# adaLN transformer block: grouped sliding-window attention, rotary embedding, gated feed-forward

A Trainium2 kernel in raw Bass, and a series of changes to it. Each change is traced through the code, then its result is given.

The kernel computes modulation rows from the conditioning, normalises and modulates each tile of 128 rows, then runs attention by steps (one batch entry and one key/value head) and units (one query tile), and ends with the gated feed-forward. PE does the matmuls and transposes into PSUM tensors such as `pS`, `pTr`, `pAv`, `pOp` and `pXx`; ACT and the vector engine empty them, Pool does masking, gating and clears, and the sync queue issues most loads and stores. Most matmul operands are kept as a rounded part and a remainder, and `mm3` adds three of the four partial products. Each engine runs its own program, and explicit semaphore counts order every hand-over; `Frame.wait` turns a unit, job or weight index into a count, inside hardware loops through registers.

## The inputs

The reference program's inputs, by name, type and shape:

~~~text
L0_attn_x: float32 [2, 1024, 512]
L0_attn_wq: float32 [512, 4096]
L0_attn_wk: float32 [512, 1024]
L0_attn_wv: float32 [512, 1024]
L0_attn_wo: float32 [4096, 512]
L0_ffn_w12: float32 [1024, 512]
L0_ffn_b12: float32 [1024]
L0_ffn_w3: float32 [512, 512]
L0_ffn_b3: float32 [512]
L0_c: float32 [2, 512]
L0_wmod: float32 [512, 3072]
~~~

## The kernel

This version passes the check below. Parts that the changes do not touch are left out, as marked.

~~~python
from contextlib import ExitStack
import concourse.bass as bass
from concourse import mybir
P = 128
F32 = mybir.dt.float32
F32R = mybir.dt.float32r
U8 = mybir.dt.uint8
ALU = mybir.AluOpType
ACT = mybir.ActivationFunctionType
AX = mybir.AxisListType
EPS = 1e-5
MIN_GATE = 0.25
LOWEST = -3.4028234663852886e38
class Frame:
    def __init__(self, eng, s, regs=None, least=None):
        self.eng, self.s, self.regs, self.least, self.turn = eng, s, regs, least, 0
        if regs is not None:
            for per, reg in regs["base"].items():
                eng.reg_mul(reg, s, per)
    def wait(self, sem, per, k):
        if self.regs is None:
            if per * self.s + k > 0:
                self.eng.wait_ge(sem, per * self.s + k)
            return
        assert per * self.least + k > 0, (per, k)
        reg = self.regs["tmp"][self.turn % len(self.regs["tmp"])]
        self.turn += 1
        self.eng.reg_add(reg, self.regs["base"][per], k)
        self.eng.wait_ge(sem, reg)
    def stand(self):
        if self.regs is not None:
            self.eng.nop(nofuse=True)
def loop_registers(eng, name, pers):
    return {"base": {per: eng.alloc_register(f"{name}_x{per}") for per in pers},
            "tmp": [eng.alloc_register(f"{name}_t{i}") for i in range(8)]}
def adaln_block(nc, x, wq, wk, wv, wo, w12, b12, w3, b3, cond, wmod, cos, sin, x1_spill, out):
    B, SEQ, D = x.shape
    DH = cos.shape[0]
    NKV = wk.shape[1] // DH
    G = wq.shape[1] // DH // NKV
    M = w3.shape[0]
    KT = D // P
    NT = SEQ // P
    CH = 4
    CT = CH * P
    SCALE = float(DH) ** -0.5
    assert (B, NT, KT, G, DH, M, D) == (2, 8, 4, 4, 128, 512, 512)
    STEPS = B * NKV
    with ExitStack() as ctx:
        def sb(name, shape, dt):
            return ctx.enter_context(nc.sbuf_tensor(name, shape, dt))
        def sem(name):
            return ctx.enter_context(nc.semaphore(name))
        base = {}
        def sbr(name, shape, dt):
            base[name] = nc.sbuf_base
            return sb(name, shape, dt)
        def over(name, region, offset, shape, dt):
            return nc.alloc_sbuf_tensor_at(name, shape, dt, offset=base[region] + offset)
# ... lines 60 to 100 left out
        h_dram = [nc.dram_tensor(f"h_dram{i}", (P, 2, KT, SEQ), F32, kind="Internal").ap() for i in range(B)]
        g_dram = nc.dram_tensor("g_dram", (2, B, D), F32, kind="Internal").ap()
        x1a = over("x1a", "tab", 0, [P, CH, D], F32)
        x1b = over("x1b", "pm", 0, [P, CH, D], F32)
        pS = ctx.enter_context(nc.psum_tensor("pS", [P, 1024], F32))
        pTr, pAv, pOp, pXx, pP0, pP1 = (ctx.enter_context(nc.psum_tensor(n, [P, 512], F32))
# ... lines 107 to 132 left out
        s_spill = [sem(f"s_spill{i}") for i in range(NT)]
        x1_in = [sem(f"x1_in{i}") for i in range(2)]
        f_pe, f_silu, f_x4, f_hi, f_lo, f_out, f_gated, f_res, f_resb = (sem(n) for n in (
            "f_pe", "f_silu", "f_x4", "f_hi", "f_lo", "f_out", "f_gated", "f_res", "f_resb"))
        s_store = [sem(f"s_store{i}") for i in range(5)]
        ROW_BLOCK = [0, 1, 3, 4, 2, 5]
        row_banks = [bank[0:B, :] for bank in (pTr, pAv, pOp, pAv, pOp, pXx)]
        ln_banks = [pP0[:], pP1[:], pS[:, 0:512], pS[:, 512:1024], pTr[:], pAv[:], pXx[:], pTr[:]]
        def l_acted(L):
            return L if L else 1
        def window(a, hp):
            return 512 * a + 256 * hp
        def halves(first, step, width):
            return bass.AP(pS, first, [[1024, P], [512 + step, 2], [256, 2], [1, width]])
        def blocks(q, part):
            return q[:, part].rearrange("p h q -> p (h q)").rearrange("p (t h q) -> p t h q", t=2 * CH, h=G)
        block = ctx.enter_context(nc.Block())
        SLOT = {"K": 0, "Q0": 1, "Q1": 2, "Q2": 3, "Q3": 4, "V": 5}
        JOBS_OF_U = [("K", "Q0"), ("Q1",), ("Q2", "Q3"), ("V",)]
        PER_J, PER_U, PER_W, PER_R, PER_V = 12, NT, 10, 10, 2
        JB = 6
        def batch_of(s0):
            return s0 // NKV
        LN0, LN_TILES = 14, 8
        FFN_JOB = JB + PER_J * STEPS - 6
        xseq = [("fin", t) for t in range(B * NT)]
        xpos = {e: i for i, e in enumerate(xseq)}
        def x_arrived(eng, e):
            i = xpos[e]
            eng.wait_ge(x_in[i % 2], 16 * (i // 2 + 1))
        def ln_job(L):
            return FFN_JOB + 12 + L - NT
        def wmod_half(i, h):
            return wmod[h * 2 * P:(h + 1) * 2 * P, i * D:(i + 1) * D].rearrange("(k p) n -> p k n", p=P)
# ... lines 167 to 172 left out
        def ln_dst(L, part):
            if L < NT:
                return hT[:, part, :, L * P:(L + 1) * P]
            return qT[(L // 4) % 2][:, part, :, (L % 4) * P:(L % 4 + 1) * P]
# ... lines 177 to 182 left out
        def _(pe):
            def mm3(o, hi_l, lo_l, hi_r, lo_r, start, stop):
                nc.tensor.matmul(o, hi_l, hi_r, start=start, stop=False, skip_group_check=True)
                nc.tensor.matmul(o, hi_l, lo_r, start=False, stop=False, skip_group_check=True)
                return nc.tensor.matmul(o, lo_l, hi_r, start=False, stop=stop, skip_group_check=True)
# ... lines 188 to 196 left out
            def scores(f, u, b):
                t = u % NT
                f.wait(j_done, PER_J, JB - 1 + (6 if t >= CH else 0) + PER_J * (u // NT))
                f.wait(u_exp, PER_U, u)
                q = qT[t // CH]
                for a in range(2):
                    lo = 0 if t else P - 64 * a
                    ks = slice(t * P - P + 64 * a + lo, t * P + 64 * a + 64)
                    for hp in range(2):
                        at = window(a, hp)
                        q_hi, q_lo = (blocks(q, i)[:, 2 * (t % CH) + a, 2 * hp:2 * hp + 2, :].rearrange(
                            "p h q -> p (h q)") for i in range(2))
                        last = mm3(pS[:, at + lo:at + 192], q_hi, q_lo, kv[:, 0, 0, ks], kv[:, 1, 0, ks], True, True)
                last.then_inc(u_scores, 1)
            def p_times_v(f, u, b):
                t = u % NT
                f.wait(u_mask, PER_U, u + 1)
                f.wait(j_done, PER_J, JB + (6 if t >= CH else 0) + PER_J * (u // NT))
                for own in ((1, 0) if t else (0,)):
                    tt = t - own
                    v_hi, v_lo = (kv[:, i, 1, tt * P:(tt + 1) * P] for i in range(2))
                    last = mm3(pAv[:], v_hi, v_lo, pm[:, own, 0].rearrange("p h q -> p (h q)"),
                               pm[:, own, 1].rearrange("p h q -> p (h q)"), own == 1 or t == 0, own == 0)
                last.then_inc(u_av, 1)
            def out_proj(f, u):
                f.wait(u_olo, PER_U, u + 1)
                f.wait(w_lo, PER_W, 10 * (u // NT) + 10)
                f.wait(u_y, PER_U, u + 1)
                for h in range(G):
                    last = mm3(pOp[:], oT[:, 0, h], oT[:, 1, h], wos[:, 0, h], wos[:, 1, h], h == 0, h == G - 1)
                last.then_inc(u_op, 1)
            def bank_free(f, per, j, r=None):
                f.wait(j_act, per, j - 1)
                if r is None:
                    f.wait(j_done, per, j - 1)
# ... lines 232 to 257 left out
            def first_transpose(L):
# ... lines 259 to 261 left out
                if L == 6:
                    pe.wait_ge(s_modT, 1)
                if L == 7:
                    pe.wait_ge(l_act, l_acted(4))
# ... lines 266 to 268 left out
            def weight_transpose(i):
                j = FFN_JOB + i
                W = 10 * STEPS + i
# ... lines 272 to 290 left out
            def slot_late(f, u, b):
# ... lines 292 to 294 left out
                if u % NT == 7:
                    f.wait(h_act, 1, 1)
                if u == 3 and b == 0:
                    pe.wait_ge(s_gdve, 6)
                if u % CH == 3:
                    turn_v(f, JB + (6 if second else 0) + PER_J * js + SLOT["V"])
            def unit_step(f, u, b, jobs, late=lambda: None, prev=True, prev2=True):
                scores(f, u, b)
                if prev2:
                    p_times_v(f, u - 2, b if u >= 2 else b - 1)
                if prev:
                    trans(f, u - 1)
                jobs()
                if prev2:
                    out_proj(f, u - 2)
                late()
            def weight_pair(u, i):
                if u < NT - 1:
                    weight_transpose(4 * (u - CH) + i)
            def mod_row(r):
# ... lines 315 to 321 left out
                if r == 5:
                    pe.wait_ge(s_modT, 2)
                for k in range(KT):
                    if r < 2 and k % 2 == 0:
                        pe.wait_ge(s_wmk[r][k // 2], 16)
                    last = nc.tensor.matmul(row_banks[r], csil[:, k, :], wm[w][:, k, :],
                                            start=(k == 0), stop=(k == KT - 1))
                last.then_inc(s_row, 1)
            def mod_columns(kind):
                pe.wait_ge(s_rowc, kind + 1)
                if kind == 2:
                    pe.wait_ge(j_done, 6)
                for k in range(KT):
                    at = 8 * kind + 2 * k
                    last = nc.tensor.transpose(pXx[:, at:at + B], crow[:, kind % 2, k * P:(k + 1) * P], ident[0:B, 0:B])
                last.then_inc(s_mod, 1)
            pe.wait_ge(s_const, 5)
            pe.wait_ge(s_c, 16)
            nc.tensor.transpose(pXx[:, 0:B * KT], c8[:], ident[0:B * KT, 0:B * KT]).then_inc(s_cT, 1)
            pe.wait_ge(s_cdve, 3)
            mod_row(0)
# ... lines 343 to 373 left out
                def first_jobs(u):
                    if b == 0 and u == 0:
                        first_transpose(7)
                        mod_row(3)
                        mod_row(4)
                        pe.wait_ge(l_act, l_acted(7))
                        turn_v(f, SLOT["V"])
                        pe.wait_ge(l_chunk0, 8)
                    if b == 1 and u == 0:
                        pe.wait_ge(h_ld[1], 32)
                    slot_jobs(f, u, b)
# ... lines 385 to 417 left out
            def ff_up(i, between=lambda: None):
                c, mp = i // 4, i % 4
                if mp == 0 and c < 2:
                    pe.wait_ge(h_ld[c], 32 + 16 * c)
                elif mp == 0:
                    pe.wait_ge(j_done, ln_job(4 * c + 3) + 1)
                if i >= 2:
                    pe.wait_ge(f_silu, i - 1)
                    pe.wait_ge(f_x4, i - 1)
                banks = [pS[:, 0:512], pS[:, 512:1024]] if i % 2 == 0 else [pTr[:], pAv[:]]
                q = qT[c % 2]
                for part in range(2):
                    m = mp + 4 * part
                    for k in range(KT):
                        last = mm3(banks[part], hT[:, 0, k, m * P:(m + 1) * P], hT[:, 1, k, m * P:(m + 1) * P],
                                   q[:, 0, k, :], q[:, 1, k, :], k == 0, k == KT - 1)
                    if part == 0:
                        between()
                last.then_inc(f_pe, 1)
            def x4_of(c):
                return wos if c % 2 == 0 else kv[:].rearrange("p i a (m t) -> p i (a m) t", m=2)
            def ff_down(i):
# ... lines 440 to 443 left out
                elif i == 0:
                    pe.wait_ge(u_y, PER_U * STEPS + 1)
                o = [pOp, pXx][i % 2]
                x4 = x4_of(c)
                for m in range(4):
                    last = mm3(o[:], x4[:, 0, m, t * P:(t + 1) * P], x4[:, 1, m, t * P:(t + 1) * P],
                               wp[:, 0, m, :], wp[:, 1, m, :], m == 0, m == 3)
                last.then_inc(f_out, 1)
            fl = Frame(pe, STEPS)
            pe.wait_ge(j_done, FFN_JOB + 12)
            p_times_v(fl, -2, 1)
            trans(fl, -1)
            pe.wait_ge(u_exp, PER_U * STEPS)
            ff_up(0)
            out_proj(fl, -2)
            p_times_v(fl, -1, 1)
            def last_unit():
                out_proj(fl, -1)
                pe.wait_ge(u_olo, PER_U * STEPS)
            pe.wait_ge(u_plo, PER_U * STEPS)
            ff_up(1, last_unit)
            ff_up(2)
            ff_up(3)
            for i in range(4, 16):
                if i < 12:
                    ln_transpose(4 + i)
                ff_up(i)
                ff_down(i - 4)
            for i in range(12, 16):
                ff_down(i)
        @block.scalar
        def _(act):
            def split_weight(f, dst, W, slot):
                f.wait(w_in[slot], 32, 16 * (W // 5 + 1))
                nc.scalar.copy(dst, st[:, slot, :]).then_inc(w_hi, 1)
            def result_hi(f, u):
                f.wait(u_av, PER_U, u + 1)
                nc.scalar.copy(oT[:, 0].rearrange("p h q -> p (h q)"), pAv[:]).then_inc(u_ohi, 1)
            def p_hi(f, u):
                f.wait(u_trans, PER_U, u + 1)
                f.wait(u_mask, PER_U, u)
                nc.scalar.copy(pT[:, 0].rearrange("p h q -> p (h q)"), pTr[:]).then_inc(u_phi, 1)
            def exps(f, u):
                f.wait(u_nbias, PER_U, u + 1)
                f.wait(u_trans, PER_U, u - 1)
                for i in range(G):
                    at = window(i // 2, i % 2) + 64 * (i // 2)
                    last = nc.scalar.activation(pr[:, u % 2, i, :], pS[:, at:at + P], ACT.Exp,
                                                bias=nb[:, u % 2, i:i + 1], scale=SCALE,
                                                accum_out=sums[:, u % 2, i:i + 1])
                last.then_inc(u_exp, 1)
            def swap(f, j):
# ... lines 496 to 498 left out
                nc.scalar.copy(rB[0:64, r, :], pP[j % 2][64:128, :])
                nc.scalar.copy(rB[64:128, r, :], pP[j % 2][0:64, :]).then_inc(j_act, 1)
            def rope_hi(f, name, ch, j, r):
                f.wait(r_sum, PER_R, r)
                if name == "K":
                    dst, src = kv[:, 0, 0, ch * CT:(ch + 1) * CT], rA[:, j % 3, :]
                else:
                    dst = blocks(qT[ch], 0)[:, :, SLOT[name] - 1, :]
                    src = rA[:, j % 3, :].rearrange("p (t q) -> p t q", q=64)
                nc.scalar.copy(dst, src).then_inc(r_hi, 1)
            def v_copy(f, j):
                f.wait(j_pe, PER_J, j + 1)
                f.wait(j_done, PER_J, j - 2)
                nc.scalar.copy(rB[:, j % 3, :], pP[j % 2][:]).then_inc(j_act, 1)
            def v_hi(f, ch, v):
                f.wait(v_turn, PER_V, v)
                nc.scalar.copy(kv[:, 0, 1, ch * CT:(ch + 1) * CT], pXx[:]).then_inc(v_half, 1)
            def jobs_act(f, u, b, js=0):
                t = u % NT
                a = t < CH
                ch = 1 if a else 0
                jb = JB + (0 if a else 6) + PER_J * js
                rb = (5 if a else 10) + PER_R * js
                def sw(n):
                    swap(f, jb + SLOT[n])
                def hi(n):
                    rope_hi(f, n, ch, jb + SLOT[n], rb + SLOT[n] + 1)
                if t % CH == 0:
                    sw("K"), sw("Q0")
                elif t % CH == 1:
                    hi("K"), hi("Q0"), sw("Q1")
                elif t % CH == 2:
                    hi("Q1"), sw("Q2"), sw("Q3")
                else:
                    hi("Q2"), hi("Q3"), v_copy(f, jb + 5), v_hi(f, ch, PER_V * js + (2 if a else 3))
            def ln_act(L):
                j = ln_job(L)
                act.wait_ge(j_pe, j + 1)
                act.wait_ge(j_done, j - 2)
                for k in range(KT):
                    last = nc.scalar.activation(rA[:, j % 3, k * P:(k + 1) * P], pP[j % 2][:, k * P:(k + 1) * P],
                                                ACT.Identity, bias=modT[:, 2, k, 1:2], scale=modT[:, 3, k, 1:2])
                last.then_inc(j_act, 1)
                act.wait_ge(j_act, j + 1)
                nc.scalar.copy(ln_dst(L, 0), rA[:, j % 3, :].rearrange("p (k t) -> p k t", k=KT)).then_inc(l_hi, 1)
            def first_act(L):
                act.wait_ge(l_tr, L + 1)
                for k in range(KT):
                    last = nc.scalar.activation(y[:, L, k * P:(k + 1) * P], ln_banks[L][:, k * P:(k + 1) * P],
                                                ACT.Identity, bias=modT[:, 0, k, 0:1], scale=modT[:, 1, k, 0:1])
                last.then_inc(l_act, 1)
            def weight_tr_act(i):
                j = FFN_JOB + i
                act.wait_ge(j_pe, j + 1)
                dst = hT[:, 0, :, i * P:(i + 1) * P] if i < 8 else wp[:, 0, 0:4, (i - 8) * P:(i - 7) * P]
                last = nc.scalar.copy(dst, pP[j % 2][:].rearrange("p (k t) -> p k t", k=KT))
                last.then_inc(j_act, 1)
            def side_act(f, b):
                kind, of = (0, 1) if b == 0 else (2, 0)
                f.wait(h_tr, 1, 1)
                f.wait(h_store, 16, 16)
                for k in range(KT):
                    last = nc.scalar.activation(hm[:, k * P:(k + 1) * P], pXx[:, k * P:(k + 1) * P], ACT.Identity,
                                                bias=modT[:, kind, k, of:of + 1], scale=modT[:, kind + 1, k, of:of + 1])
                last.then_inc(h_act, 1)
                f.wait(h_act, 1, 1)
                nc.scalar.copy(hs[:, 0], hm[:].rearrange("p (k t) -> p k t", k=KT)).then_inc(h_hi, 1)
            def splits(f, u, b):
                for k, dst in weight_pieces(u):
                    if k >= 10:
                        f.wait(j_pe, PER_J, JB + k - 10 + 1)
                    split_weight(f, dst[0], k, k % 5)
            def unit_step(f, u, b, jobs, prev=True, prev2=True, split=True):
                if u == 2:
                    f.wait(u_scores, PER_U, u + 1)
                    splits(f, u, b)
                if prev2:
                    result_hi(f, u - 2)
                if prev:
                    p_hi(f, u - 1)
                exps(f, u)
                jobs()
                if split and u in (3, 4, 5):
                    splits(f, u, b)
            act.dma_start(c8[:], cond.rearrange("b (k p) -> (b k) p", p=P)).then_inc(s_c, 16)
            act.dma_start(wm[0][:, 2:4, :], wmod_half(0, 1)).then_inc(s_wmk[0][1], 16)
            act.wait_ge(s_cT, 1)
            nc.scalar.activation(cT[:, 0].rearrange("p b k -> p (b k)"), pXx[:, 0:B * KT], ACT.Exp, scale=-1.0
                                 ).then_inc(s_cact, 1)
            def row_copy(r, slot):
                act.wait_ge(s_row, r + 1)
                nc.scalar.copy(crow[:, slot, :], row_banks[r]).then_inc(s_rowc, 1)
            f0 = Frame(act, 0)
            row_copy(0, 0)
            split_weight(f0, wp[:, 0, 0, :], 0, 0)
            split_weight(f0, wp[:, 0, 1, :], 1, 1)
            row_copy(1, 1)
            act.wait_ge(s_modT, 1)
            for L in (0, 2, 3):
                first_act(L)
            split_weight(f0, wp[:, 0, 2, :], 2, 2)
            for name in SLOT:
                j = SLOT[name]
                if name == "V":
                    v_copy(f0, j)
                else:
                    swap(f0, j)
                if j:
                    rope_hi(f0, list(SLOT)[j - 1], 0, j - 1, j)
                if j < 3:
                    split_weight(f0, wp[:, 0, j + 3, :], j + 3, (j + 3) % 5)
            first_act(4)
            first_act(5)
            row_copy(2, 0)
            first_act(6)
            regs = loop_registers(act, "act", (PER_J, PER_U, PER_W, PER_V, 32, 1, 16))
            for b in range(B):
                s0 = b * NKV
                f = Frame(act, s0)
                def first_jobs(u):
                    if b == 0 and u == 1:
                        act.wait_ge(s_row, 5)
                    if b == 0 and u == 0:
                        first_act(7)
                        row_copy(3, 1)
                        v_hi(f, 0, 1)
                    jobs_act(f, u, b)
                for u in range(2):
                    unit_step(f, u, b, lambda: first_jobs(u), prev=s0 > 0 or u > 0, prev2=s0 > 0)
                if b == 0:
                    act.wait_ge(s_row, 6)
                else:
                    act.wait_ge(s_modT, 2)
                with nc.scalar.Fori(s0, s0 + NKV - 1) as s:
                    f = Frame(act, s, regs, s0)
                    for u in range(2, NT + 2):
                        unit_step(f, u, b, lambda: jobs_act(f, u, b, js=u // NT))
                        if u == 6:
                            side_act(f, b)
                f = Frame(act, s0 + NKV - 1)
                for u in range(2, NT):
                    def jobs():
                        if b == 0 or u < CH:
                            jobs_act(f, u, b)
                        elif u < NT - 1:
                            weight_tr_act(4 * (u - CH)), weight_tr_act(4 * (u - CH) + 1)
                    unit_step(f, u, b, jobs, split=b == 0)
                    if u == 6:
                        side_act(f, b)
                    if b == 1 and CH <= u < NT - 1:
                        weight_tr_act(4 * (u - CH) + 2), weight_tr_act(4 * (u - CH) + 3)
            fl = Frame(act, STEPS)
            result_hi(fl, -2)
            p_hi(fl, -1)
            result_hi(fl, -1)
            def ff_act(i):
                c, mp = i // 4, i % 4
                act.wait_ge(f_pe, i + 1)
                if i >= 2:
                    act.wait_ge(f_x4, i - 1)
                bank = pS[:, 0:512] if i % 2 == 0 else pTr[:]
                nc.scalar.activation(pr[:, i % 2].rearrange("p h q -> p (h q)"), bank, ACT.Silu,
                                     bias=b12T[:, mp:mp + 1]).then_inc(f_silu, 1)
                act.wait_ge(f_x4, i + 1)
                if c >= 2 and mp == 0:
                    act.wait_ge(f_out, 4 * (c - 1))
                if c == 0 and mp == 0:
                    act.wait_ge(u_op, PER_U * STEPS)
                x4 = wos if c % 2 == 0 else kv[:].rearrange("p i a (m t) -> p i (a m) t", m=2)
                nc.scalar.copy(x4[:, 0, mp, :], rB[:, i % 3, :]).then_inc(f_hi, 1)
            act.wait_ge(s_b12, 16)
            for i in range(16):
                if 4 <= i < 12:
                    ln_act(4 + i)
                ff_act(i)
        @block.vector
        def _(dve):
            def result_lo(f, u):
                f.wait(u_ohi, PER_U, u + 1)
                nc.vector.tensor_tensor(oT[:, 1].rearrange("p h q -> p (h q)"), pAv[:],
                                        oT[:, 0].rearrange("p h q -> p (h q)"), ALU.subtract).then_inc(u_olo, 1)
            def p_lo(f, u):
                f.wait(u_phi, PER_U, u + 1)
                nc.vector.tensor_tensor(pT[:, 1].rearrange("p h q -> p (h q)"), pTr[:],
                                        pT[:, 0].rearrange("p h q -> p (h q)"), ALU.subtract).then_inc(u_plo, 1)
            def merge(f, u):
                f.wait(u_scores, PER_U, u + 1)
                f.stand()
                if u % NT == 0:
                    nc.vector.memset(pS[:, 0:512].rearrange("p (h k) -> p h k", h=2)[:, :, 0:P], LOWEST)
                    nc.vector.memset(pS[:, 512:1024].rearrange("p (h k) -> p h k", h=2)[:, :, 0:64], LOWEST
                                     ).then_inc(u_fill, 1)
                    f.wait(u_fill, 1, u // NT + 1)
# ... lines 692 to 695 left out
                nc.vector.tensor_reduce(mx[:, u % 2, :].rearrange("p (a h) -> p a h", a=2), halves(0, 64, P),
                                        AX.X, ALU.max, negate=True).then_inc(u_max, 1)
                f.wait(u_max, PER_U, u + 1)
                nc.vector.tensor_scalar(nb[:, u % 2, :], mx[:, u % 2, :], SCALE, None, ALU.mult
                                        ).then_inc(u_nbias, 1)
            def recip(f, u):
                f.wait(u_exp, PER_U, u + 1)
                nc.vector.reciprocal(rs[:, u % 2, :], sums[:, u % 2, :]).then_inc(u_rsum, 1)
            def rope_cos(f, ch, j):
                f.wait(j_act, PER_J, j + 1)
                f.wait(j_done, PER_J, j - 2)
                nc.vector.tensor_tensor(rA[:, j % 3, :], pP[j % 2][:], tab[:, 0, ch * CT:(ch + 1) * CT],
                                        ALU.mult).then_inc(r_cos, 1)
# ... lines 709 to 713 left out
            def rope_lo(f, name, ch, j, r):
# ... lines 715 to 718 left out
                else:
                    src = rA[:, j % 3, :].rearrange("p (t q) -> p t q", q=64)
                    dst, hi = (blocks(qT[ch], i)[:, :, SLOT[name] - 1, :] for i in (1, 0))
                nc.vector.tensor_tensor(dst, src, hi, ALU.subtract).then_inc(j_done, 1)
            def v_lo(f, ch, v):
                f.wait(v_half, PER_V, v)
                nc.vector.tensor_tensor(kv[:, 1, 1, ch * CT:(ch + 1) * CT], pXx[:],
                                        kv[:, 0, 1, ch * CT:(ch + 1) * CT], ALU.subtract).then_inc(j_done, 1)
            def add_y(f, u, b):
                t = u % NT
                f.wait(u_op, PER_U, u + 1)
                dve.wait_ge(s_zero, NKV - 1 + (NT if b else 0))
                nc.vector.tensor_tensor(y[:, t, :], y[:, t, :], pOp[:], ALU.add).then_inc(u_y, 1)
            def jobs_dve(f, u, b, mid, js=0):
                t = u % NT
# ... lines 734 to 737 left out
                def cos_(n):
                    rope_cos(f, ch, jb + SLOT[n])
                def sum_(n):
                    rope_sum(f, jb + SLOT[n], rb + SLOT[n] + 1)
                def lo(n):
                    rope_lo(f, n, ch, jb + SLOT[n], rb + SLOT[n] + 1)
# ... lines 744 to 751 left out
            def late_dve(f, u, js=0):
                if u % CH == 3:
                    a = u % NT < CH
                    v_lo(f, 1 if a else 0, PER_V * js + (2 if a else 3))
            def ln_stats(L):
                src = y[:, L % NT, :]
                if L < NT:
                    dve.wait_ge(x0_in[L], 16)
                else:
                    dve.wait_ge(s_fin, L + 1)
                nc.vector.bn_stats(stat[:, L % 2, :], src).then_inc(l_stat, 1)
                dve.wait_ge(l_stat, 2 * L + 1)
                nc.vector.bn_aggr(mv[:, L % 2, 0:2], stat[:, L % 2, :]).then_inc(l_stat, 1)
                dve.wait_ge(l_stat, 2 * L + 2)
                nc.vector.tensor_scalar(mv[:, L % 2, 2:3], mv[:, L % 2, 1:2], EPS, None, ALU.add
                                        ).then_inc(l_var, 1)
            def ln_apply(L):
                dve.wait_ge(l_rstd, L + 1)
                if L >= NT + 2:
                    dve.wait_ge(j_pe, ln_job(L - 2) + 1)
                src = y[:, L % NT, :]
                nc.vector.tensor_scalar(src if L < NT else xh[:, L % 2, :], src, mv[:, L % 2, 0:1], mv[:, L % 2, 3:4],
                                        ALU.subtract, ALU.mult).then_inc(l_norm, 1)
            def ln_lo(L):
                j = ln_job(L)
                dve.wait_ge(l_hi, L - 7)
                nc.vector.tensor_tensor(ln_dst(L, 1), rA[:, j % 3, :].rearrange("p (k t) -> p k t", k=KT),
                                        ln_dst(L, 0), ALU.subtract).then_inc(j_done, 1)
            def first_tile(L):
                if L == 1:
                    dve.wait_ge(l_tr, L + 1)
                    for k in range(KT):
                        last = nc.vector.tensor_scalar(y[:, L, k * P:(k + 1) * P], ln_banks[L][:, k * P:(k + 1) * P],
                                                       modT[:, 1, k, 0:1], modT[:, 0, k, 0:1], ALU.mult, ALU.add)
                    last.then_inc(l_dve, 1)
                    dve.wait_ge(l_dve, 1)
                else:
                    dve.wait_ge(l_act, l_acted(L))
                done = L + 2 if L > 1 else 3 - L
                h = y[:, L, :].rearrange("p (k t) -> p k t", k=KT)
                nc.vector.tensor_copy(ln_dst(L, 0), h).then_inc(l_dve, 1)
                dve.wait_ge(l_dve, done)
                nc.vector.tensor_tensor(ln_dst(L, 1), h, ln_dst(L, 0), ALU.subtract).then_inc(l_chunk0, 1)
            def weight_tr_lo(i):
                j = FFN_JOB + i
# ... lines 797 to 818 left out
            def split_weight(f, dst, W, slot):
                f.wait(w_hi, PER_W, W + 1)
                nc.vector.tensor_tensor(dst[1], st[:, slot, :], dst[0], ALU.subtract).then_inc(w_lo, 1)
            def splits(f, u):
                for k, dst in weight_pieces(u):
                    split_weight(f, dst, k, k % 5)
            def unit_step(f, u, b, jobs, late=lambda: None, prev=True, prev2=True, split=True):
                merge(f, u)
                if u == 2:
                    splits(f, u)
                if prev2:
                    result_lo(f, u - 2)
                if prev:
                    p_lo(f, u - 1)
                jobs(lambda: recip(f, u))
                if u == 4:
                    side_stats(f)
                if split and u in (3, 4, 5):
                    splits(f, u)
                if prev2:
                    b2 = b if u >= 2 else b - 1
                    add_y(f, u - 2, b2)
                if u == 4:
                    side_apply(f)
                if u == 6:
                    side_lo(f)
                late()
# ... lines 846 to 850 left out
            nc.vector.tensor_tensor(csil[:].rearrange("p k b -> p b k"),
                                    pXx[:, 0:B * KT].rearrange("p (b k) -> p b k", b=B), cT[:, 1], ALU.mult
                                    ).then_inc(s_cdve, 1)
            for a in range(2):
                nc.vector.tensor_copy(swapped[0:64, a, :], rA[0:64, 2, P * a:P * a + 64])
                nc.vector.tensor_copy(swapped[64:128, a, :], rA[64:128, 2, P * a + 64:P * a + P]
                                      ).then_inc(s_cdve, 1)
            f0 = Frame(dve, 0)
            ln_stats(0), ln_stats(1)
            for L in range(4):
                ln_apply(L)
                if L < 2:
                    ln_stats(L + 2)
            def mod_out(kind):
                dve.wait_ge(s_mod, 2 * (kind // 2) + 2)
                at = pXx[:, 8 * kind:8 * kind + 8].rearrange("p (k b) -> p k b", k=KT)
                if kind % 2 == 0:
                    nc.vector.tensor_copy(modT[:, kind], at)
                else:
                    nc.vector.tensor_scalar(modT[:, kind], at, 1.0, None, ALU.add).then_inc(s_modT, 1)
            def split_first(k):
                split_weight(f0, (wp[:, 0, k, :], wp[:, 1, k, :]), k, k % 5)
            split_first(0)
            split_first(1)
            mod_out(0)
            mod_out(1)
            dve.wait_ge(s_modT, 1)
            for L in (1, 0, 2, 3):
                first_tile(L)
            split_first(2)
            def gate_row(gate):
                bank, g = row_banks[4 + gate], grow[:, gate, :]
                dve.wait_ge(s_row, gate + 5)
                nc.vector.tensor_scalar(g, bank, 0.0, 0.5, ALU.is_ge, ALU.subtract).then_inc(s_gdve, 1)
                dve.wait_ge(s_gdve, 3 * gate + 1)
                nc.vector.scalar_tensor_tensor(out=gmag[:], in0=g, scalar=4.0, in1=bank, op0=ALU.mult,
                                               op1=ALU.mult).then_inc(s_gdve, 1)
                dve.wait_ge(s_gdve, 3 * gate + 2)
                nc.vector.scalar_tensor_tensor(out=g, in0=gmag[:], scalar=2 * MIN_GATE, in1=g, op0=ALU.max,
                                               op1=ALU.mult).then_inc(s_gdve, 1)
            names = list(SLOT)
            ln_stats(4), ln_stats(5)
            ln_apply(4), ln_apply(5)
            dve.wait_ge(s_tab[0], 32)
            for i in range(5):
                rope_cos(f0, 0, i)
                if i < 3:
                    split_first(3 + i)
                if i:
                    rope_lo(f0, names[i - 1], 0, i - 1, i)
                if i < 2:
                    ln_stats(6 + i)
                rope_sum(f0, i, i + 1)
                if i < 2:
                    ln_apply(6 + i)
            rope_lo(f0, "Q3", 0, 4, 5)
            first_tile(4)
# ... lines 908 to 910 left out
            for b in range(B):
# ... lines 912 to 920 left out
                def first_jobs(u, mid):
                    if (b, u) == (0, 0):
                        first_tile(6)
                        first_tile(7)
                        v_lo(f, 0, 1)
                    jobs_dve(f, u, b, mid)
# ... lines 927 to 935 left out
                for u in range(2, NT):
# ... lines 937 to 941 left out
                            if u < NT - 1:
                                weight_tr_lo(4 * (u - CH)), weight_tr_lo(4 * (u - CH) + 1)
                    def late():
                        if b == 0 or u < CH:
                            late_dve(f, u)
                        elif u < NT - 1:
                            weight_tr_lo(4 * (u - CH) + 2), weight_tr_lo(4 * (u - CH) + 3)
                    unit_step(f, u, b, jobs, late, split=b == 0)
            fl = Frame(dve, STEPS)
            result_lo(fl, -2)
            p_lo(fl, -1)
            add_y(fl, -2, 1)
            result_lo(fl, -1)
            add_y(fl, -1, 1)
            dve.wait_ge(s_b12, 16)
            def ff_x4(i):
                mp = i % 4
                dve.wait_ge(f_silu, i + 1)
                if i >= 3:
                    dve.wait_ge(f_hi, i - 2)
                    dve.wait_ge(f_lo, i - 2)
                bank = pS[:, 512:1024] if i % 2 == 0 else pAv[:]
                nc.vector.scalar_tensor_tensor(out=rB[:, i % 3, :], in0=bank, scalar=b12T[:, 4 + mp:5 + mp],
                                               in1=pr[:, i % 2].rearrange("p h q -> p (h q)"), op0=ALU.add,
                                               op1=ALU.mult).then_inc(f_x4, 1)
# ... lines 967 to 993 left out
        def _(pool):
# ... lines 995 to 1020 left out
            def ln_rstd(L):
                pool.wait_ge(l_var, L + 1)
                nc.gpsimd.tensor_tensor(mv[:, L % 2, 3:4], mv[:, L % 2, 2:3], half[:], ALU.pow).then_inc(l_rstd, 1)
            def side_rstd(f):
                f.wait(h_var, 1, 1)
                nc.gpsimd.tensor_tensor(hmv[:, 3:4], hmv[:, 2:3], half[:], ALU.pow).then_inc(h_rstd, 1)
            def unit_step(f, u, b, jobs, prev=True):
                if prev:
                    mask(f, u - 1)
                normalise(f, u)
                jobs()
                if u == 4:
                    side_rstd(f)
            def finish(f, u, b):
                t = u % NT
                f.wait(u_y, PER_U, u + 2)
                pool.wait_ge(ga_in, 16)
                nc.gpsimd.tensor_tensor(y[:, t, :], y[:, t, :], bc[:, 0, b, :], ALU.mult).then_inc(s_gated, 1)
# ... lines 1039 to 1042 left out
            def spill(t):
                pool.wait_ge(s_fin, t + 1)
                pool.dma_start(x1_spill[t * P:(t + 1) * P, :], y[:, t, :]).then_inc(s_spill[t], 16)
            def clear_y(t):
                pool.wait_ge(s_spill[t], 16)
                pool.memset(y[:, t, :], 0.0).then_inc(s_zero, 1)
# ... lines 1049 to 1077 left out
            def clear_all():
                pool.wait_ge(l_chunk0, 8)
                pool.memset(y[:, 0:NT // 2], 0.0).then_inc(u_y, 1)
                pool.memset(y[:, NT // 2:NT], 0.0).then_inc(s_zero, NKV - 1)
            regs = loop_registers(pool, "pool", (PER_J, PER_U, 1))
# ... lines 1083 to 1103 left out
                    def jobs():
                        if b == 0 or u < CH:
                            jobs_pool(f, u, b)
# ... lines 1107 to 1132 left out
        def _(sp):
# ... lines 1134 to 1139 left out
            def column_piece(w, col):
                return w.rearrange("(k p) n -> p k n", p=P)[:, :, bass.ds(col, DH)]
            def load_wo(f, g):
                for h in range(G):
                    load_piece(f, 6 + h, wo[bass.ds(g * (G * DH) + h * DH, DH), :])
# ... lines 1145 to 1157 left out
            def load_first(L):
                sp.dma_start(y[:, L, :], x[0, L * P:(L + 1) * P, :]).then_inc(x0_in[L], 16)
# ... lines 1160 to 1163 left out
            def load_wmod(i):
                sp.dma_start(wm[i][:], wmod[:, i * D:(i + 1) * D].rearrange("(k p) n -> p k n", p=P)
                             ).then_inc(s_wm[i], 16)
# ... lines 1167 to 1184 left out
            sp.dma_start(b12T[:], b12.rearrange("(m p) -> p m", p=P),
                         allow_slow_non_contiguous=True).then_inc(s_b12, 16)
            def load_side(f, b, t):
                f.wait(h_store, 16, 16)
# ... lines 1189 to 1236 left out
            for i in range(12):
                W = 10 * STEPS + i
# ... lines 1239 to 1246 left out
                if i == 8:
                    sp.wait_ge(j_done, JB + PER_J * (STEPS - 1) + 5)
                    for t in range(4):
                        sp.wait_ge(s_spill[t], 16)
                    sp.dma_start(x1a[:], x1_spill[0:CT, :].rearrange("(t p) d -> p t d", p=P)
                                 ).then_inc(x1_in[0], 16)
            sp.wait_ge(u_scores, PER_U * STEPS - CH)
            load_h(qT[0][:], 1, 0, (0, 1, 2, 3))
            store_side(Frame(sp, STEPS - 1), 1, NKV - 1)
            sp.wait_ge(u_scores, PER_U * STEPS)
            load_h(qT[1][:], 1, 1, (4, 5, 6, 7))
            sp.dma_start(bc[:, 1].rearrange("p b d -> p (b d)"), g_dram[1].rearrange(
# ... lines 1259 to 1264 left out
            for t in range(4, 8):
                sp.wait_ge(s_spill[t], 16)
            sp.wait_ge(u_av, PER_U * STEPS)
            sp.dma_start(x1b[:], x1_spill[CT:2 * CT, :].rearrange("(t p) d -> p t d", p=P)).then_inc(x1_in[1], 16)
            for i in range(2 * NT):
# ... lines 1270 to 1274 left out
_INS = ["L0_attn_x", "L0_attn_wq", "L0_attn_wk", "L0_attn_wv", "L0_attn_wo", "L0_ffn_w12", "L0_ffn_b12", "L0_ffn_w3",
        "L0_ffn_b3", "L0_c", "L0_wmod"]
def kernel(**inputs):
# ... lines 1278 to 1283 left out
    def take(name, a):
        arrays[name] = a
        args.append(nc.dram_tensor(name, a.shape, _mybir.dt.from_np(a.dtype), kind="ExternalInput").ap())
# ... lines 1287 to 1294 left out
    spill = nc.dram_tensor("x1_spill", (seq, 512), _mybir.dt.float32, kind="Internal").ap()
    out = nc.dram_tensor("out_0_dram", (2, 1024, 512), _mybir.dt.float32, kind="ExternalOutput").ap()
# ... lines 1297 to 1300 left out
~~~

## The check

Each version is built for the chip and then run in the instruction-level simulator with its race detector on. The run must end, and the outputs must be finite and agree with the reference within bounds. A version can fail by a data race (a PSUM bank conflict among them), a semaphore race, a deadlock, NaN or inf, wrong values, a read of memory that it has not written, or a refusal by the build. The simulator fills memory that was never written with NaN and refuses most reads of bytes that still belong to an earlier tile.

## Change 1, to the kernel above

This one passes the check and is taken as given; a later change starts from it.

~~~diff
--- before.py
+++ after.py
@@ -607,22 +607,21 @@
                     rope_hi(f0, list(SLOT)[j - 1], 0, j - 1, j)
                 if j < 3:
                     split_weight(f0, wp[:, 0, j + 3, :], j + 3, (j + 3) % 5)
-            first_act(4)
-            first_act(5)
+                if j >= 2:
+                    first_act(2 + j)
             row_copy(2, 0)
-            first_act(6)
             regs = loop_registers(act, "act", (PER_J, PER_U, PER_W, PER_V, 32, 1, 16))
             for b in range(B):
                 s0 = b * NKV
                 f = Frame(act, s0)
                 def first_jobs(u):
                     if b == 0 and u == 1:
-                        act.wait_ge(s_row, 5)
+                        act.wait_ge(s_row, 4)
                     if b == 0 and u == 0:
-                        first_act(7)
-                        row_copy(3, 1)
                         v_hi(f, 0, 1)
                     jobs_act(f, u, b)
+                    if b == 0 and u == 0:
+                        row_copy(3, 1)
                 for u in range(2):
                     unit_step(f, u, b, lambda: first_jobs(u), prev=s0 > 0 or u > 0, prev2=s0 > 0)
                 if b == 0:
@@ -643,10 +642,10 @@
                         elif u < NT - 1:
                             weight_tr_act(4 * (u - CH)), weight_tr_act(4 * (u - CH) + 1)
                     unit_step(f, u, b, jobs, split=b == 0)
+                    if b == 1 and CH <= u < NT - 1:
+                        weight_tr_act(4 * (u - CH) + 2), weight_tr_act(4 * (u - CH) + 3)
                     if u == 6:
                         side_act(f, b)
-                    if b == 1 and CH <= u < NT - 1:
-                        weight_tr_act(4 * (u - CH) + 2), weight_tr_act(4 * (u - CH) + 3)
             fl = Frame(act, STEPS)
             result_hi(fl, -2)
             p_hi(fl, -1)
~~~

## Change 2, to the kernel above

This one passes the check and is taken as given; a later change starts from it.

~~~diff
--- before.py
+++ after.py
@@ -142,6 +142,8 @@
             return L if L else 1
         def window(a, hp):
             return 512 * a + 256 * hp
+        def av_halves(other):
+            return pAv[:, 0:256], other[:, 0:256]
         def halves(first, step, width):
             return bass.AP(pS, first, [[1024, P], [512 + step, 2], [256, 2], [1, width]])
         def blocks(q, part):
@@ -208,15 +210,25 @@
                             "p h q -> p (h q)") for i in range(2))
                         last = mm3(pS[:, at + lo:at + 192], q_hi, q_lo, kv[:, 0, 0, ks], kv[:, 1, 0, ks], True, True)
                 last.then_inc(u_scores, 1)
-            def p_times_v(f, u, b):
+            def p_times_v(f, u, b, other=pOp):
                 t = u % NT
                 f.wait(u_mask, PER_U, u + 1)
                 f.wait(j_done, PER_J, JB + (6 if t >= CH else 0) + PER_J * (u // NT))
-                for own in ((1, 0) if t else (0,)):
+                f.wait(u_y, PER_U, u + 1)
+                o = av_halves(other)
+                for a in range(2):
+                    own = 1 - a if t else 0
                     tt = t - own
                     v_hi, v_lo = (kv[:, i, 1, tt * P:(tt + 1) * P] for i in range(2))
-                    last = mm3(pAv[:], v_hi, v_lo, pm[:, own, 0].rearrange("p h q -> p (h q)"),
-                               pm[:, own, 1].rearrange("p h q -> p (h q)"), own == 1 or t == 0, own == 0)
+                    p_hi, p_lo = (pm[:, own, i, :, 64 * a:64 * a + 64] for i in range(2))
+                    last = mm3(o[a], v_hi, v_lo, p_hi, p_lo, True, t == 0)
+                for v, p in ((0, 0), (0, 1), (1, 0)) if t else ():
+                    for a in range(2):
+                        rows = slice(64 * a, 64 * a + 64)
+                        own = a
+                        last = nc.tensor.matmul(o[a], kv[rows, v, 1, (t - own) * P:(t - own + 1) * P],
+                                                pm[rows, own, p, :, 64 * a:64 * a + 64],
+                                                start=False, stop=v == 1, skip_group_check=True)
                 last.then_inc(u_av, 1)
             def out_proj(f, u):
                 f.wait(u_olo, PER_U, u + 1)
@@ -456,7 +468,8 @@
             pe.wait_ge(u_exp, PER_U * STEPS)
             ff_up(0)
             out_proj(fl, -2)
-            p_times_v(fl, -1, 1)
+            pe.wait_ge(h_act, STEPS)
+            p_times_v(fl, -1, 1, pXx)
             def last_unit():
                 out_proj(fl, -1)
                 pe.wait_ge(u_olo, PER_U * STEPS)
@@ -476,9 +489,11 @@
             def split_weight(f, dst, W, slot):
                 f.wait(w_in[slot], 32, 16 * (W // 5 + 1))
                 nc.scalar.copy(dst, st[:, slot, :]).then_inc(w_hi, 1)
-            def result_hi(f, u):
+            def result_hi(f, u, other=pOp):
                 f.wait(u_av, PER_U, u + 1)
-                nc.scalar.copy(oT[:, 0].rearrange("p h q -> p (h q)"), pAv[:]).then_inc(u_ohi, 1)
+                for a, bank in enumerate(av_halves(other)):
+                    last = nc.scalar.copy(oT[:, 0, :, 64 * a:64 * a + 64], bank.rearrange("p (h q) -> p h q", h=G))
+                last.then_inc(u_ohi, 1)
             def p_hi(f, u):
                 f.wait(u_trans, PER_U, u + 1)
                 f.wait(u_mask, PER_U, u)
@@ -650,7 +665,7 @@
             fl = Frame(act, STEPS)
             result_hi(fl, -2)
             p_hi(fl, -1)
-            result_hi(fl, -1)
+            result_hi(fl, -1, pXx)
             def ff_act(i):
                 c, mp = i // 4, i % 4
                 act.wait_ge(f_pe, i + 1)
@@ -673,10 +688,13 @@
                 ff_act(i)
         @block.vector
         def _(dve):
-            def result_lo(f, u):
+            def result_lo(f, u, other=pOp):
                 f.wait(u_ohi, PER_U, u + 1)
-                nc.vector.tensor_tensor(oT[:, 1].rearrange("p h q -> p (h q)"), pAv[:],
-                                        oT[:, 0].rearrange("p h q -> p (h q)"), ALU.subtract).then_inc(u_olo, 1)
+                for a, bank in enumerate(av_halves(other)):
+                    last = nc.vector.tensor_tensor(oT[:, 1, :, 64 * a:64 * a + 64],
+                                                   bank.rearrange("p (h q) -> p h q", h=G),
+                                                   oT[:, 0, :, 64 * a:64 * a + 64], ALU.subtract)
+                last.then_inc(u_olo, 1)
             def p_lo(f, u):
                 f.wait(u_phi, PER_U, u + 1)
                 nc.vector.tensor_tensor(pT[:, 1].rearrange("p h q -> p (h q)"), pTr[:],
~~~

## Change 3, on top of change 2

~~~diff
--- before.py
+++ after.py
@@ -969,7 +969,7 @@
             result_lo(fl, -2)
             p_lo(fl, -1)
             add_y(fl, -2, 1)
-            result_lo(fl, -1)
+            result_lo(fl, -1, pXx)
             add_y(fl, -1, 1)
             dve.wait_ge(s_b12, 16)
             def ff_x4(i):
~~~

This change makes the last `result_lo` on the vector engine read its second half from `pXx` instead of `pOp`. Two things are to be checked: whether the last `p_times_v`, `result_hi` and `result_lo` all use `pXx` for that half, and whether `pXx` is free when `p_times_v` writes it and stays unchanged until `result_lo` has read it.

PE issues `p_times_v(fl, -1, 1, pXx)`, ACT runs `result_hi(fl, -1, pXx)`, and the vector engine now runs `result_lo(fl, -1, pXx)`. All three index `av_halves(other)`, so half 1 is `pXx[:, 0:256]` for the writer and both readers. `result_hi` waits for `u_av`, raised by the last matmul, and `result_lo` waits for `u_ohi`. The remainder in `oT[:, 1]` is therefore taken from the product itself.

The last earlier readers of `pXx` are `side_act` and the V copies. `side_act` raises `h_act` once per step, and PE stands at `pe.wait_ge(h_act, STEPS)`. `v_lo` raises `j_done`; at u = -1 `p_times_v` waits for JB + 6 + 12 * STEPS - 12, which is `FFN_JOB`, so every projection job is closed.

After the write, PE runs the first part of `ff_up(1, last_unit)` into `pTr` and `out_proj(fl, -1)` into `pOp`. `last_unit` then waits `pe.wait_ge(u_olo, PER_U * STEPS)`, the count this `result_lo` completes. `ff_down(1)`, the next user of `pXx`, comes later. The bank is free before the write and intact through both reads.

Verdict: it passes the check.

Result: the version passed the check.

## Change 4, to the kernel above

~~~diff
--- before.py
+++ after.py
@@ -862,7 +862,7 @@
                 if L < 2:
                     ln_stats(L + 2)
             def mod_out(kind):
-                dve.wait_ge(s_mod, 2 * (kind // 2) + 2)
+                dve.wait_ge(s_mod, kind + 1)
                 at = pXx[:, 8 * kind:8 * kind + 8].rearrange("p (k b) -> p k b", k=KT)
                 if kind % 2 == 0:
                     nc.vector.tensor_copy(modT[:, kind], at)
@@ -870,13 +870,14 @@
                     nc.vector.tensor_scalar(modT[:, kind], at, 1.0, None, ALU.add).then_inc(s_modT, 1)
             def split_first(k):
                 split_weight(f0, (wp[:, 0, k, :], wp[:, 1, k, :]), k, k % 5)
-            split_first(0)
-            split_first(1)
             mod_out(0)
             mod_out(1)
             dve.wait_ge(s_modT, 1)
-            for L in (1, 0, 2, 3):
+            first_tile(3)
+            split_first(0)
+            for L in range(3):
                 first_tile(L)
+            split_first(1)
             split_first(2)
             def gate_row(gate):
                 bank, g = row_banks[4 + gate], grow[:, gate, :]
@@ -889,8 +890,8 @@
                 nc.vector.scalar_tensor_tensor(out=g, in0=gmag[:], scalar=2 * MIN_GATE, in1=g, op0=ALU.max,
                                                op1=ALU.mult).then_inc(s_gdve, 1)
             names = list(SLOT)
-            ln_stats(4), ln_stats(5)
-            ln_apply(4), ln_apply(5)
+            ln_stats(4)
+            ln_apply(4)
             dve.wait_ge(s_tab[0], 32)
             for i in range(5):
                 rope_cos(f0, 0, i)
~~~

This change makes `mod_out` wait for `kind + 1` on `s_mod`, reorders the `first_tile` and `split_first` calls on the vector engine, and removes the early `ln_stats(5)` and `ln_apply(5)`. Two things are to be checked: whether each `l_dve` count awaited in `first_tile` is reached in the new order, and whether every tile still gets the `ln_stats` and `ln_apply` that the `l_stat` and `l_rstd` counts assume.

`first_tile` awaits `done = L + 2 if L > 1 else 3 - L`, counts 5, 3, 2 and 4 for tiles 3, 0, 1 and 2. Called first, `first_tile(3)` raises `l_dve` to 1 and waits for 5, which only later calls on the same queue could supply. The diff also drops `ln_stats(5)`: tiles 0 to 4 leave `l_stat` at 10, so `ln_stats(6)` raises it to 11 and awaits 13. Both are faults, yet both stand behind `mod_out(0)` in the vector program.

`mod_out(0)` now starts at `s_mod` 1, after `mod_columns(0)`, and reads `pXx` columns 0 to 7. `mod_columns(1)` writes columns 8 to 15 behind no wait of its own but `pe.wait_ge(s_rowc, kind + 1)`, a count ACT raises in `row_copy(1, 1)` without any wait on the vector engine. The former threshold of 2 put the read behind both writes.

`pXx` is one 2 KiB bank. The Trainium skill, "PSUM — Partial Sum Buffer", says two engines in one bank and quadrant collide even on disjoint columns. Nothing orders this read and write, so they race before either other fault is reached.

Verdict: it fails with a data race.

Result: the version failed with a data race.

~~~text
PsumBankConflict: PSUM bank conflict (core 0): PE WRITE(pXx) and the earlier DVE READ(pXx) both use PSUM bank 5, partitions 0-31, and nothing orders them: the earlier instruction is DVE instruction #24 and engine PE is only synchronized with DVE instructions through #23. Two engines may not access one 2048-byte PSUM bank within the same 32-partition quadrant at the same time, reads included and whether or not their bytes overlap (here partitions 0-127 on DVE and 0-127 on PE): the bank is one single-ported RAM per partition and the hardware does not arbitrate. On trn2 the NEFF runs to completion and NRT reports TRAINIUM_NC_ERROR_TYPE_PSUM_COLLISION (NRT_EXEC_COMPLETED_WITH_ERR, code 1004), a colliding read can return corrupted data and a colliding Activation or DVE write is mostly dropped; measured for every pairing of a PE write, an Activation read or write and a DVE read or write in one block, clean across quadrants and across banks. Order the two with a semaphore wait, or put them on different banks. (neuron-cc's scheduler fences such pairs, in a pass concourse does not run; Tile serializes the accesses to each PSUM bank.)
[cut]
~~~

## Change 5, on top of change 1

~~~diff
--- before.py
+++ after.py
@@ -590,12 +590,12 @@
                 nc.scalar.copy(crow[:, slot, :], row_banks[r]).then_inc(s_rowc, 1)
             f0 = Frame(act, 0)
             row_copy(0, 0)
+            row_copy(1, 1)
             split_weight(f0, wp[:, 0, 0, :], 0, 0)
+            act.wait_ge(s_modT, 1)
+            for L in range(3):
+                first_act(L)
             split_weight(f0, wp[:, 0, 1, :], 1, 1)
-            row_copy(1, 1)
-            act.wait_ge(s_modT, 1)
-            for L in (0, 2, 3):
-                first_act(L)
             split_weight(f0, wp[:, 0, 2, :], 2, 2)
             for name in SLOT:
                 j = SLOT[name]
@@ -642,10 +642,10 @@
                         elif u < NT - 1:
                             weight_tr_act(4 * (u - CH)), weight_tr_act(4 * (u - CH) + 1)
                     unit_step(f, u, b, jobs, split=b == 0)
+                    if u == 6:
+                        side_act(f, b)
                     if b == 1 and CH <= u < NT - 1:
                         weight_tr_act(4 * (u - CH) + 2), weight_tr_act(4 * (u - CH) + 3)
-                    if u == 6:
-                        side_act(f, b)
             fl = Frame(act, STEPS)
             result_hi(fl, -2)
             p_hi(fl, -1)
~~~

This change moves `row_copy(1, 1)` ahead of the first `split_weight` on ACT, runs `first_act` for tiles 0 to 2 before the second `split_weight`, and puts `side_act` before the second pair of `weight_tr_act` calls. Two things are to be checked: whether `first_act` and `first_tile` together modulate each tile exactly once, and whether the vector engine can raise `s_modT` before ACT raises `w_hi` to 2.

ACT now calls `first_act` for tiles 0, 1 and 2, and the `SLOT` loop adds tiles 4 to 7. On the vector engine the `L == 1` branch of `first_tile` still applies `modT` to tile 1 and writes `y[:, 1]`. Tile 1 is thus modulated by both engines and tile 3 by neither. This is a fault, but every `first_act` call stands behind `act.wait_ge(s_modT, 1)`.

Up to that wait ACT has run `row_copy(0, 0)`, `row_copy(1, 1)` and `split_weight(f0, wp[:, 0, 0, :], 0, 0)`, so `w_hi` is 1. The split that makes it 2 comes after the wait. On the vector engine `split_first(0)` passes with `w_hi` at 1, and `split_first(1)` waits for W + 1 = 2. `mod_out(0)` and `mod_out(1)` follow it, and `mod_out(1)` is the first to raise `s_modT`.

The circle is closed: ACT needs `s_modT` at 1 before its second split, and the vector engine needs that split before it can raise `s_modT`. Both programs run in order, so neither passes. The machine stops there, before tiles 1 and 3 matter and long before the moved `side_act`.

Verdict: it deadlocks.

Result: the version deadlocked.

~~~text
DeadlockException: Deadlock detected!
simulate(): machine quiescent with 17 timeline(s) still parked — deadlock:
  core 0 I-114: parked on SemWait { wait: SyncWait { sync_type: semaphore, id: 190, ant_name: Some("l_chunk0"), wait_mode: sem_ge_imm, wait_value: Some(2), wait_reg: None }, receive_overhead_ns: 12 }
  core 0 I-3447: parked on SemWait { wait: SyncWait { sync_type: semaphore, id: 121, ant_name: Some("s_modT"), wait_mode: sem_ge_imm, wait_value: Some(1), wait_reg: None }, receive_overhead_ns: 4 }
  core 0 I-4684: parked on SemWait { wait: SyncWait { sync_type: semaphore, id: 155, ant_name: Some("w_hi"), wait_mode: sem_ge_imm, wait_value: Some(2), wait_reg: None }, receive_overhead_ns: 7 }
[cut]
~~~

## Change 6, on top of change 3

~~~diff
--- before.py
+++ after.py
@@ -665,7 +665,7 @@
             fl = Frame(act, STEPS)
             result_hi(fl, -2)
             p_hi(fl, -1)
-            result_hi(fl, -1, pXx)
+            result_hi(fl, -1)
             def ff_act(i):
                 c, mp = i // 4, i % 4
                 act.wait_ge(f_pe, i + 1)
~~~

This change makes the last `result_hi` on ACT read its second half from `pOp`, while `p_times_v` and `result_lo` keep `pXx`. Two things are to be checked: whether the two parts in `oT` still give `out_proj` the last unit's product within bounds, given that `mm3` omits the low-by-low term, and whether ACT's read of `pOp` is ordered against both `out_proj` writes around it.

Call `pXx[:, 0:256]` A and `pOp[:, 0:256]` X. X is finite, because `out_proj(fl, -2)` wrote all of `pOp[:]`. ACT stores X, rounded, in half 1 of `oT[:, 0]`; `result_lo` stores A minus that stored copy in `oT[:, 1]`. With `wos` as w_hi + w_lo, `mm3` adds X·w_hi + X·w_lo + (A - X)·w_hi, in which the X·w_hi terms cancel and A·w_hi + X·w_lo remains.

The wanted value is A·w_hi + A·w_lo. The difference, (A - X)·w_lo, is the omitted low-by-low term, and w_lo is only the remainder of the weight after `split_weight` has rounded it. Together with the rounding of the stored remainder, half 1 drops to single-rounded precision, in 64 query rows of one unit.

ACT's read waits for `u_av`, raised after `out_proj(fl, -2)` on PE; `p_times_v` itself waited on `u_y` for `add_y(fl, -2)`, the vector reader of `pOp`. `out_proj(fl, -1)` waits for `u_olo`, which `result_lo` raises only after `u_ohi` from ACT's second copy. The read lies strictly between both writes.

Verdict: it passes the check.

Result: the version passed the check.
